# A change to a kernel

A Trainium2 kernel in raw Bass. Each change is traced through the code before it is run; then its result is given, and at the end why.

## The inputs

From the reference program:

~~~python
kernel_name = 'mk_gnn_preln_d2_gnn_r32_8db48f'
~~~

The reference program's inputs, by name, type and shape:

~~~text
x: float32 [625, 512]
src: int32 [10000]
dst: int32 [10000]
edge_type_3: int32 [10000]
node_type_3: int32 [625]
L0_gnn_W_rel: float32 [3, 512, 512]
L0_gnn_b_rel: float32 [3, 512]
L0_gnn_W_self: float32 [3, 512, 512]
L0_gnn_b_self: float32 [3, 512]
L1_gnn_W_qkv: float32 [1536, 512]
L1_gnn_b_qkv: float32 [1536]
L1_gnn_W_ff: float32 [512, 512]
L1_gnn_b_ff: float32 [512]
~~~

## The kernel

This version passes the check below. Parts that the changes do not touch are left out, as marked.

~~~python
from contextlib import ExitStack
import concourse.bass as bass
from concourse import mybir
F32 = mybir.dt.float32
F32R = mybir.dt.float32r
F16 = mybir.dt.float16
F8 = mybir.dt.float8e4
U32 = mybir.dt.uint32
I32 = mybir.dt.int32
ALU = mybir.AluOpType
ACT = mybir.ActivationFunctionType
AX = mybir.AxisListType
P = 128
# ... lines 14 to 16 left out
def gnn_kernel(nc, x_d, src_d, dst_d, etype_d, ntype_d, wrel_d, brel_d, wself_d, bself_d,
               wqkv_d, bqkv_d, wff_d, bff_d, out_d):
    N, D = x_d.shape
    E = src_d.shape[0]
    R = wrel_d.shape[0]
    T = wself_d.shape[0]
    DK = 64
    H = D // DK
    KD = D // P
    NT = -(-N // P)
    NP = NT * P
# ... lines 28 to 35 left out
    HALF = NP // 2
# ... lines 37 to 41 left out
    BROWS = 2 * BG + R + T
    NS, NPR = 3, 6
    assert (N, D, E, R, T) == (625, 512, 10000, 3, 3) and EC * EL == E
    with ExitStack() as ctx:
# ... lines 46 to 49 left out
        xs = sb("xs", [P, NT, D], F32)
        ident = sb("ident", [P, P], F32)
        ident_r = sb("ident_r", [P, P], F32R)
        ident16 = sb("ident16", [P, P], F16)
        bhl = sb("bhl", [BROWS, D], F32R)
# ... lines 55 to 64 left out
        cnt6 = sb("cnt6", [BROWS, NP], F32R)
# ... lines 66 to 83 left out
        neg_max = sb("neg_max", [P, NT, H], F32)
        denom = sb("denom", [P, NT, H], F32)
# ... lines 86 to 88 left out
        W_BYTES = 2 * KD * D * 4
        RAW_BYTES = KD * D * 4
        ctx.enter_context(nc.sbuf_tensor("arena", [P, 167936 // 4], F32))
        arena0 = nc.sbuf_base - 167936
        def place(name, offset, shape, dt):
            return nc.alloc_sbuf_tensor_at(name, shape, dt, offset=arena0 + offset)
# ... lines 95 to 97 left out
        o_r4 = o_raw + 2 * RAW_BYTES + 2048
        o_ss = o_r4 + 4 * 4 * D * 2 * 4
# ... lines 100 to 102 left out
        zT = [place("zT_even", o_z0, [P, 2, KD, NP], F32R), place("zT_odd", o_z1, [P, 2, KD, NP], F32R)]
        h2T = place("h2T", o_z1, [P, 2, KD, NP], F32R)
        w_hl = [place(f"w_hl{i}", o_w + i * W_BYTES, [P, 2, KD, D], F32R) for i in range(2)]
# ... lines 106 to 120 left out
        edges_f = place("edges_f", o_r4 + 58752, [EC, 3, EL], F32)
        below = place("below", o_r4 + 60256, [P, P], F32)
        ones = place("ones", o_r4 + 60768, [P, P], F32)
        bounds = place("bounds", o_r4 + 64000, [1, 3, 32], I32)
        bounds_f = place("bounds_f", o_r4 + 64384, [1, 4, 32], F32)
        tile_iota = place("tile_iota", o_r4 + 61280, [P, 8], F32)
        full = place("full", o_r4 + 61312, [P, NT], F32)
        above = place("above", o_r4 + 61344, [P, T, NT], F32)
        place_f = place("place_f", o_r4 + 61408, [P, NT, T], F32)
        place_n = place("place_n", o_r4 + 61472, [P, NT], F32)
        zero_rows = place("zero_rows", o_ss, [P, D], F32)
        mlog = place("mlog", o_r4 + 43136, [P, 2, 512], F32)
        self_sum = place("self_sum", o_ss, [P, NT, D], F32)
        in0 = place("in0", o_z0, [P, NT, D], F32)
        wqkvT = place("wqkvT", o_r4, [P, 2, KD, 3 * D], F32R)
        wffT = place("wffT", o_r4 + 49152, [P, 2, KD, D], F32R)
        q_st = place("q_st", o_z0, [P, H, NP], F32R)
# ... lines 138 to 153 stand in the diff
        s_edges = sem("s_edges")
        s_nodes = sem("s_nodes")
        s_x = sem("s_x")
        s_bias = sem("s_bias")
        s_b0 = sem("s_b0")
        s_bhi = sem("s_bhi")
        s_blo = sem("s_blo")
# ... lines 161 to 183 left out
        s_self = sem("s_self")
        s_var = sem("s_var")
        s_factor = sem("s_factor")
        s_std = sem("s_std")
# ... lines 188 to 191 left out
        s_wlo = sem("s_wlo")
        s_unit = sem("s_unit")
        s_uhi = sem("s_uhi")
        s_ufree = sem("s_ufree")
        s_gemm = sem("s_gemm")
        s_acc = sem("s_acc")
# ... lines 198 to 200 left out
        s_mask = sem("s_mask")
        s_qk = sem("s_qk")
        s_qhi = sem("s_qhi")
# ... lines 204 to 207 left out
        s_smax = sem("s_smax")
        s_exp = sem("s_exp")
        s_tr = sem("s_tr")
        s_pta = sem("s_pta")
        s_ptd = sem("s_ptd")
        s_pv = sem("s_pv")
        s_norm = sem("s_norm")
        s_rb = sem("s_rb")
        s_rsb = sem("s_rsb")
        s_msg = sem("s_msg")
        s_mhi = sem("s_mhi")
        s_mlo = sem("s_mlo")
        s_ff = sem("s_ff")
# ... lines 221 to 223 left out
        def z_units(r):
            return [("z", r, dt, half) for dt in range(KD) for half in range(2)]
        schedule = [("cnt", 0, 0), ("cnt", 1, 0)] + z_units(0) + z_units(1)
        for it in range(NT):
            schedule += [("gemm", 0, it), ("m", it, 0), ("m", it, 1)]
        schedule += z_units(2)
        wt_units = [("wt", g, kt) for g in range(3) for kt in range(KD)]
        for it in range(NT):
            schedule += [("gemm", 1, it)] + wt_units[3 * it:3 * it + 3]
        schedule += [("wt", 3, 0), ("wt", 3, 1)]
        for it in range(NT):
            schedule += [("gemm", 2, it), ("sum", it)]
            if it >= 2:
                schedule.append(("h2T", it - 2, 0))
            schedule.append(("ln", it))
            if it == 0:
# ... lines 240 to 247 stand in the diff
        pipe_side = {w: [] for w in range(NW)}
        pipe_side[PIPE_FROM] += [("turn", 0), ("turn", 1)]
        for t in range(SORTED):
            pipe_side[PIPE_FROM + t * PIPE_OVER // SORTED] += [("self", t)] + [("turn", t + 2)] * (t + 2 < SORTED)
# ... lines 252 to 255 left out
        act_units = [u for u in ring if u[0] in ("z", "wt", "h2T", "q", "k")]
        act_done = {u: n + 1 for n, u in enumerate(act_units)}
        m_units = [u for u in ring if u[0] == "m"]
        def m_cols(part):
            return (0, 4 * P) if part == 0 else (4 * P, P)
        TURN, PV, RB, FF, FF_STEP = 3.2, 2.8, 10.8, 2.2, 0.3
        placed = []
        for n in range(NT * H):
            placed += [(n, "score", n), (n + 0.1, "smax", n), (n + 0.7, "exp", n)]
        turn_at = [TURN + 4 * f / NT for f in range(NT * NT * H // 4)]
        for f, at in enumerate(turn_at):
            placed += [(at, "turn", f), (at + 0.1, "fill", f)]
        pv_at = [turn_at[((2 * n + 2) * NT - 1) // 4] + PV for n in range(NT * KD)]
        placed += [(pv_at[n // 2 * 2 + 1], "pv", n) for n in range(NT * KD)]
        for it in range(NT):
            msg_at = max(pv_at[(it + 1) * KD - 1], it * H + RB) + 0.1
            placed += [((it + 1) * H, "norm", it), (it * H + RB, "rb", it)]
            if it < NT - 1:
                placed += [(msg_at, "msg", it * KD + a) for a in range(KD)]
                placed += [(msg_at + FF + FF_STEP * kt, "ff", it * KD + kt) for kt in range(KD)]
                placed.append((msg_at + FF + FF_STEP * (KD - 1) + 0.1, "out", it))
            else:
                pair_at = [max(pv_at[it * KD + a // 2 * 2 + 1], it * H + RB) + 0.1 for a in range(KD)]
# ... lines 279 to 285 stand in the diff
        def pv_place(it, a):
            return banks[:, 4, a * P:(a + 1) * P] if it < NT - 1 else banks[:, a, 0:P]
        def split_count(n):
            return 4 * min(n, KD) + 2 * max(n - KD, 0)
# ... lines 290 to 295 left out
        def _(sp):
# ... lines 297 to 299 left out
            sp.dma_start(xs[:, 0:NT - 1, :], x_d[0:(NT - 1) * P, :].rearrange("(t p) d -> p t d", p=P)
                         ).then_inc(s_x, 16)
            sp.dma_start(xs[0:EVEN, NT - 1, :], x_d[(NT - 1) * P:(NT - 1) * P + EVEN, :]).then_inc(s_x, 16)
            sp.dma_start(xs[EVEN:LAST, NT - 1, :], x_d[(NT - 1) * P + EVEN:N, :]).then_inc(s_x, 16)
# ... lines 304 to 309 left out
            for half, (t0, t1) in enumerate(((0, 2), (2, SORTED))):
                sp.dma_start(hs[:, t0:t1, :], sorted_d[t0 * P:t1 * P, :].rearrange("(t p) d -> p t d", p=P)
                             ).then_inc(s_hs[half], 16)
            self_weights(1)
            self_weights(2)
            for q in range(R + 4):
# ... lines 316 to 319 left out
                if q >= 2 and q - 2 < R:
                    sp.wait_ge(s_wlo, KD * (q - 1))
                elif q >= 2:
                    sp.wait_ge(s_unit, number[("wt", q - 2 - R, KD - 1)] + 1)
# ... lines 324 to 339 left out
        def _(pool):
            nc.gpsimd.memset(ntype_i[:], 0).then_inc(s_fill, 1)
            nc.gpsimd.memset(xs[:, NT - 1, :], 0.0).then_inc(s_fill, 1)
            nc.gpsimd.memset(ident[:], 0.0).then_inc(s_fill, 1)
# ... lines 344 to 359 left out
            nc.gpsimd.tensor_copy(ident16[:], ident[:]).then_inc(s_fill, 1)
            nc.gpsimd.tensor_copy(ident_r[:], ident[:]).then_inc(s_ident, 1)
# ... lines 362 to 378 left out
            def weights_lo(q, kt):
                pool.wait_ge(s_whi, q + 1)
                nc.gpsimd.tensor_tensor(w_hl[q % 2][:, 1, kt], raw[q % 2][:, kt],
                                        w_hl[q % 2][:, 0, kt].bitcast(F32), ALU.subtract).then_inc(s_wlo, 1)
# ... lines 383 to 395 left out
            for it in range(NT):
                nc.gpsimd.indirect_dma_start(self_sum[:, it, :], None, self_d,
                                             bass.IndirectOffsetOnAxis(ap=place_u[:, it:it + 1], axis=0)
                                             ).then_inc(s_self, 16)
            for kt in range(KD):
                weights_lo(1, kt)
            for n, u in enumerate(m_units):
                _, it, part = u
                c0, cn = m_cols(part)
                pool.wait_ge(s_ln, n + 1)
                pool.wait_ge(s_ufree, number[u] + 1)
# ... lines 407 to 410 left out
            for it in range(NT):
                pool.wait_ge(s_bias, BIASES_IN)
                pool.wait_ge(s_y, it + 1)
                nc.gpsimd.tensor_tensor(xs[:, it, :], xs[:, it, :], bff_rows[:], ALU.add).then_inc(s_xb, 1)
            pool.wait_ge(s_xb, NT)
            for n, (a, hh) in enumerate(KCOPY_POOL):
                pool.wait_ge(s_qk, split_count(a + 1))
                if n:
                    pool.wait_ge(s_kcl, n)
                me, other = 64 * hh, 64 - 64 * hh
                nc.gpsimd.tensor_copy(k_lo[other:other + 64, 2 * a + hh, :],
                                      k_lo[me:me + 64, 2 * a + hh, :].bitcast(F32)).then_inc(s_kcl, 1)
            pool.wait_ge(s_kcl, len(KCOPY_POOL))
            for n in range(NT * KD):
                it, a = divmod(n, KD)
                pool.wait_ge(s_mhi, n + 1)
# ... lines 427 to 429 left out
        def _(act):
# ... lines 431 to 438 left out
            for g in range(3):
                act.dma_start(b_raw[g * BG:g * BG + R, :], brel_d).then_inc(s_bias, 16)
                act.dma_start(b_raw[g * BG + R:g * BG + R + T, :], bself_d).then_inc(s_bias, 16)
            def weights_hi(q):
# ... lines 443 to 445 left out
                else:
                    act.wait_ge(s_gemm, q - 1)
                nc.scalar.activation(w_hl[q % 2][:, 0], raw[q % 2][:], ACT.Copy).then_inc(s_whi, 1)
            def standard_deviation(layer, t0, t1, count):
                act.wait_ge(s_var, count)
                nc.scalar.activation(rstd[:, layer, t0:t1, 0], mv[:, layer, t0:t1, 1], ACT.Sqrt,
                                     bias=eps_c[:]).then_inc(s_std, 1)
            def store_window(w):
                act.wait_ge(s_slot, G * (w + 1))
                nc.scalar.activation(adjT[:, :, :, w * WIN:(w + 1) * WIN],
                                     banks[:, w % 2, 0:NT * R * WIN].rearrange("p (t r i) -> p t r i", t=NT, r=R),
                                     ACT.Copy).then_inc(s_adj, 1)
# ... lines 458 to 460 left out
            act.dma_start(sorted_d.rearrange("(t p) d -> p t d", p=P),
                          zero_rows[:].unsqueeze(1).broadcast_to([P, SORTED, D])).then_inc(s_zero, 16)
# ... lines 463 to 465 left out
            def rows0(it):
                nc.scalar.activation(in0[:, it, :], xs[:, it, :], ACT.Relu, bias=shift[:, 0, it:it + 1],
                                     scale=rstd[:, 0, it, 1:2]).then_inc(s_y0, 1)
            def h16_hi(it):
                act.wait_ge(s_y0, it + 1)
                nc.scalar.activation(h16[:, 0, it, :], in0[:, it, :], ACT.Copy).then_inc(s_h16hi, 1)
            for it in range(NT):
                rows0(it)
            act.dma_start(bv_rows[:], bqkv_d[2 * D:3 * D].partition_broadcast(P)).then_inc(s_bias, 16)
            act.dma_start(bff_rows[:], bff_d.partition_broadcast(P)).then_inc(s_bias, 16)
            def unit_part(u):
                kind = u[0]
                if kind not in ("z", "wt", "h2T", "q", "k"):
                    return
                act.wait_ge(s_unit, number[u] + 1)
                if kind == "h2T":
                    it = u[1]
                    ins = nc.scalar.activation(h2T[:, 0, :, it * P:(it + 1) * P],
                                               bank(u).rearrange("p (k i) -> p k i", k=KD), ACT.Relu)
                elif kind == "z":
                    _, r, dt, half = u
                    if u == ("z", 0, 0, 0):
                        act.wait_ge(s_h16lo, NT)
                    if u == ("z", 1, 0, 0):
                        act.wait_ge(s_kept, 16 * SORTED)
                    ins = nc.scalar.activation(zT[r % 2][:, 0, dt, half * HALF:(half + 1) * HALF],
                                               bank(u)[:, 0:HALF], ACT.Copy)
                elif kind == "wt":
                    _, g, kt = u
                    if u == ("wt", 0, 0):
                        act.wait_ge(s_mask, len(m_units))
                    to = wqkvT[:, 0, kt, g * D:(g + 1) * D] if g < 3 else wffT[:, 0, kt, :]
                    ins = nc.scalar.activation(to, bank(u), ACT.Copy)
                else:
                    _, a, half = u
                    n = a if kind == "k" else KD + a
                    if n == 0:
# ... lines 503 to 509 stand in the diff
            def pipe_copy(u):
                kind, t = u
                act.wait_ge(s_pipe, pipe_no[u] + 1)
                if kind == "turn":
# ... lines 514 to 516 left out
                    ins = nc.scalar.activation(to, pipe_bank(u).rearrange("p (k i) -> p k i", k=KD), ACT.Copy)
                else:
                    ins = nc.scalar.activation(hs[:, t, :], pipe_bank(u), ACT.Copy)
                ins.then_inc(s_pcopy, 1)
            for w in range(NW):
# ... lines 522 to 524 left out
                    store_window(w)
                if w == 4:
                    act.wait_ge(s_bias, BIASES_IN)
                    nc.scalar.activation(bhl[:], b_raw, ACT.Copy).then_inc(s_bhi, 1)
                if 9 <= w < 9 + NT:
# ... lines 530 to 536 stand in the diff
                    cn = m_cols(u[2])[1]
                    act.wait_ge(s_mc, n_ln + 1)
                    if n_ln >= 2:
                        act.wait_ge(s_mask, n_ln - 1)
                    nc.scalar.activation(mlog[:, n_ln % 2, 0:cn], mcount[:, n_ln % 2, 0:cn], ACT.Ln
                                         ).then_inc(s_ln, 1)
                    n_ln += 1
                    continue
                if u[0] == "ln":
# ... lines 546 to 548 left out
                    if it >= 2:
                        act.wait_ge(s_unit, number[("h2T", it - 2, 0)] + 1)
                    nc.scalar.activation(ybuf[:, it % 2, :], xs[:, it, :], ACT.Identity, bias=shift[:, 1, it:it + 1],
                                         scale=rstd[:, 1, it, 1:2]).then_inc(s_y, 1)
                    if it == NT - 1:
                        nc.scalar.activation(warm[:, 1:2], eps_c[:], ACT.Exp)
                    continue
                if u[0] in ("gemm", "sum"):
                    continue
                unit_part(u)
                if u[0] == "k" and u[2] == 1:
                    a = u[1]
                    for hh in range(2):
                        me, other = 64 * hh, 64 - 64 * hh
                        act.wait_ge(s_qk, 4 * a + hh + 1)
                        nc.scalar.activation(k_hi[other:other + 64, 2 * a + hh, :],
                                             k_hi[me:me + 64, 2 * a + hh, :].bitcast(F32), ACT.Copy
                                             ).then_inc(s_kcp, 1)
                if u[0] == "q" and u[2] == 1:
                    a = u[1]
# ... lines 569 to 605 stand in the diff
            def chain(ins):
                links[0] += 1
                ins.then_inc(s_chain, 1)
                dve.wait_ge(s_chain, links[0])
            nc.vector.memset(b_raw, 0.0).then_inc(s_b0, 1)
# ... lines 611 to 615 left out
            chain(nc.vector.tensor_scalar(tiles_i[:, 0, :], edges_i[:, 0, :], 7, None, ALU.arith_shift_right))
            nc.vector.scalar_tensor_tensor(out=edges_f[:, 1, :], in0=tiles_i[:, 1, :], scalar=float(KEYS - WIN),
                                           in1=edges_i[:, 1, :], op0=ALU.mult, op1=ALU.add)
            chain(nc.vector.scalar_tensor_tensor(out=edges_f[:, 2, :], in0=tiles_i[:, 0, :], scalar=float(R),
                                                 in1=edges_i[:, 2, :], op0=ALU.mult, op1=ALU.add))
            def statistics(layer, it):
                chain(nc.vector.bn_stats(stats[:, it, :], xs[:, it, :]))
                return nc.vector.bn_aggr(mv[:, layer, it, :], stats[:, it, :])
# ... lines 624 to 639 left out
            nc.vector.scalar_tensor_tensor(out=edges_f[:, 0, :], in0=tiles_i[:, 0, :], scalar=-float(P),
                                           in1=edges_i[:, 0, :], op0=ALU.mult, op1=ALU.add).then_inc(s_keys, 1)
            nc.vector.tensor_scalar(edges_f[:, 1, :], edges_f[:, 1, :], 1.0, None, ALU.add).then_inc(s_keys, 1)
# ... lines 643 to 704 left out
            def factors(layer, t0, t1):
                chain(nc.vector.reciprocal(rstd[:, layer, t0:t1, 1], rstd[:, layer, t0:t1, 0]))
                nc.vector.scalar_tensor_tensor(out=shift[:, layer, t0:t1], in0=mv[:, layer, t0:t1, 0], scalar=-1.0,
                                               in1=rstd[:, layer, t0:t1, 1], op0=ALU.mult, op1=ALU.mult
                                               ).then_inc(s_factor, 1)
# ... lines 710 to 745 left out
            def unit_part(u):
                kind = u[0]
                b = bank(u)
                dve.wait_ge(s_unit, number[u] + 1)
                if u in act_done:
                    dve.wait_ge(s_uhi, act_done[u])
                if kind == "h2T":
# ... lines 753 to 756 left out
                    ).then_inc(s_ufree, 1)
                elif kind == "cnt":
                    half = u[1]
# ... lines 760 to 762 left out
                    nc.vector.tensor_tensor(cnt6[lo_rows, cols], b[lo_rows, 0:HALF],
                                            cnt6[lo_rows, cols].bitcast(F32), ALU.subtract).then_inc(s_ufree, 1)
                elif kind == "z":
                    _, r, dt, half = u
                    cols = slice(half * HALF, (half + 1) * HALF)
                    nc.vector.tensor_tensor(zT[r % 2][:, 1, dt, cols], b[:, 0:HALF],
                                            zT[r % 2][:, 0, dt, cols].bitcast(F32), ALU.subtract
                                            ).then_inc(s_ufree, 1)
                elif kind == "wt":
                    _, g, kt = u
                    to = (lambda part: wqkvT[:, part, kt, g * D:(g + 1) * D]) if g < 3 else \
                         (lambda part: wffT[:, part, kt, :])
                    nc.vector.tensor_tensor(to(1), b, to(0).bitcast(F32), ALU.subtract).then_inc(s_ufree, 1)
                elif kind == "m":
                    _, it, part = u
# ... lines 778 to 783 left out
                    nc.vector.tensor_scalar(mask_add[:, it, c0:c0 + cn], b[:, 0:cn], 0.0, BIG,
                                            ALU.is_equal, ALU.mult).then_inc(s_ufree, 1)
                elif kind == "v":
                    jt = u[1]
                    dve.wait_ge(s_bias, BIASES_IN)
# ... lines 789 to 802 stand in the diff
                    nc.vector.tensor_tensor(q_st[other:other + 64, 2 * a + hh, :], f[me:me + 64],
# ... lines 804 to 810 stand in the diff
                for hh in range(2):
                    me = 64 * hh
                    dve.wait_ge(s_qk, 4 * a + hh + 1)
                    nc.vector.tensor_tensor(k_lo[me:me + 64, 2 * a + hh, :], f[me:me + 64],
                                            k_hi[me:me + 64, 2 * a + hh, :].bitcast(F32), ALU.subtract
                                            ).then_inc(s_qk, 1)
                    if (a, hh) in KCOPY_DVE:
                        other = 64 - 64 * hh
                        dve.wait_ge(s_qk, 4 * a + hh + 3)
                        nc.vector.tensor_copy(k_lo[other:other + 64, 2 * a + hh, :],
                                              k_lo[me:me + 64, 2 * a + hh, :].bitcast(F32)).then_inc(s_kcd, 1)
            dve.wait_ge(s_keys, PICKED)
            dve.wait_ge(s_fill, 11)
            chain(nc.vector.tensor_scalar(picked_row[:], picked[:, 0, :], 1.0, None, ALU.add))
# ... lines 825 to 833 left out
            ins.then_inc(s_var, 1)
            dve.wait_ge(s_fill, FILLS)
            sorted_places()
            dve.wait_ge(s_std, 1)
# ... lines 838 to 844 left out
            for w in range(NW):
# ... lines 846 to 852 left out
                if w == 8:
                    biases()
                if w == 10:
                    dve.wait_ge(s_bhi, 1)
# ... lines 857 to 880 stand in the diff
                    dve.wait_ge(s_mask, 2 * (it + 1))
                    if n >= NS:
# ... lines 883 to 893 stand in the diff
                        dve.wait_ge(s_pv, (4 * n + 3 - NT * H) // (2 * NT) + 1)
                    nc.vector.tensor_copy(pT[:, 4 * n % (NT * H):4 * n % (NT * H) + 4, :],
                                          banks[:, 5 + n % 2, :].rearrange("p (s i) -> p s i", s=4)
                                          ).then_inc(s_ptd, 1)
                elif kind == "norm":
                    dve.wait_ge(s_exp, H * (n + 1))
                    if n >= 1:
                        dve.wait_ge(s_rb, n)
                    chain(nc.vector.reciprocal(recip[:, n % 2, :], denom[:, n, :]))
                    chain(nc.vector.scalar_tensor_tensor(out=norm[:], in0=neg_max[:, n, :], scalar=BIG / 2,
                                                         in1=recip[:, n % 2, :], op0=ALU.is_lt, op1=ALU.mult))
                    spread = norm[:].unsqueeze(2).broadcast_to([P, H, DK])
                    chain(nc.vector.tensor_copy(norm_hl[:, 0], spread))
                    nc.vector.tensor_tensor(norm_hl[:, 1], spread, norm_hl[:, 0].bitcast(F32),
                                            ALU.subtract).then_inc(s_norm, 1)
                elif kind == "msg":
                    it, a = divmod(n, KD)
                    if it == NT - 1:
                        dve.wait_ge(s_pv, n + 1)
                    elif a == 0:
                        dve.wait_ge(s_pv, KD * (it + 1))
                    if a == 0:
                        dve.wait_ge(s_rsb, it + 1)
                    if it >= 1:
                        dve.wait_ge(s_mlo, n + 1 - KD)
                    nc.vector.tensor_tensor(msg_f[:, a], pv_place(it, a), r_sb[:, a],
                                            ALU.mult).then_inc(s_msg, 1)
                elif kind == "out":
                    dve.wait_ge(s_ff, n + 1)
                    dve.wait_ge(s_xb, n + 1)
                    if n >= 2:
# ... lines 925 to 930 stand in the diff
            PASSES = ((0, 0), (0, 1), (1, 0))
            pe.wait_ge(s_fill, 4)
            pe.wait_ge(s_keys, 2)
            for k in range(2):
                ins = mm(banks[0:NW, 2, k * EC:(k + 1) * EC], chunk_mm[:, k:k + 1].broadcast_to([EC, NW]),
                         ident[0:EC, 0:EC], start=(k == 0), stop=True, skip_group_check=True)
            ins.then_inc(s_prep, 1)
            pe.wait_ge(s_keys, WINDOW_CHUNKS)
            mm(banks[0:EC, 3, 64:64 + NW], win_c[:, 2:3].broadcast_to([NW, EC]), ident[0:NW, 0:NW], start=True,
               stop=True, skip_group_check=True).then_inc(s_prep, 1)
            pe.wait_ge(s_keys, PICK)
            for k in range(2):
                ins = mm(banks[0:EL, 4, k * NW * G:(k + 1) * NW * G], edges_f[:, k, :],
                         pick[:].rearrange("c w k -> c (w k)"), start=(k == 0), stop=True, skip_group_check=True)
            ins.then_inc(s_prep, 1)
            for k, col in enumerate((2, 1)):
                mm(banks[0:1, 3, k * NW:(k + 1) * NW], win_c[:, col:col + 1], ident[0:NW, 0:NW],
# ... lines 948 to 954 left out
            nc.tensor.transpose(banks[:, 4, 400:400 + NT], ntype_f[:], ident[0:NT, 0:NT]).then_inc(s_prep, 1)
# ... lines 956 to 958 left out
            def first_chunks(w):
                if w >= 2:
                    pe.wait_ge(s_adj, w - 1)
                for k in range(G):
                    pe.wait_ge(s_hot, w * G + k + 1)
                    mm(banks[:, w % 2, 0:KEYS], row_hot[:, w % 2, k, :], key_hot[:, w % 2, k, :],
                       start=(k == 0), stop=True, skip_group_check=True).then_inc(s_slot, 1)
# ... lines 966 to 975 left out
            def all_chunks():
                with pe.If(widest > G):
                    pe.wait_ge(s_adj, NW)
                    for w in range(NW):
# ... lines 980 to 982 left out
                        mm(banks[:, w % 2, 500:501], ident16[:], ident16[:, 0:1], start=True, stop=True,
                           skip_group_check=True)
                        with pe.Fori(0, count, F):
                            pe.wait_ge(s_further, pe.snap(filled, min_val=1, max_val=1 << 20))
                            pe.reg_add(filled, filled, F)
                            for k in range(F):
                                mm(banks[:, w % 2, 0:KEYS], further_row[:, k, :], further_key[:, k, :],
                                   start=False, stop=True, skip_group_check=True).then_inc(s_taken, 1)
                        mm(banks[:, w % 2, 500:501], ident16[:], ident16[:, 0:1], start=False, stop=True,
                           skip_group_check=True).then_inc(s_again, 1)
# ... lines 993 to 1009 left out
            def take_bank(u):
                if number[u] == 0:
                    pe.wait_ge(s_keys, BIASES)
                if number[u] >= 3:
                    pe.wait_ge(s_ufree, number[u] - 2)
            def unit(u):
# ... lines 1016 to 1024 left out
                elif kind == "cnt":
                    half = u[1]
# ... lines 1027 to 1032 left out
                    for it in range(NT):
                        a, z = max(it * P, half * HALF), min((it + 1) * P, (half + 1) * HALF)
                        if a < z:
                            mm(b[0:BROWS, a - half * HALF:z - half * HALF], mask6[:, it, :],
                               ident16[:, a - it * P:z - it * P], start=(a == half * HALF), stop=False,
                               skip_group_check=True)
# ... lines 1039 to 1047 left out
                elif kind == "z":
                    _, r, dt, half = u
# ... lines 1050 to 1054 left out
                    def add(adj, pick, start, stop):
                        for n, (p, jt) in enumerate(pick):
                            ins = mm(b[:, 0:HALF], h16[:, p, jt, feats], adj[:, jt, r, cols],
                                     start=(start and n == 0), stop=(stop and n == len(pick) - 1),
                                     skip_group_check=True)
# ... lines 1060 to 1064 left out
                elif kind == "m":
                    _, it, part = u
                    tiles = range(4) if part == 0 else range(4, NT)
                    items = [(r, jt) for jt in tiles for r in range(R)]
                    def add(adj, pick, start, stop):
                        for n, (r, jt) in enumerate(pick):
                            rows = (jt - tiles[0]) * P
                            ins = mm(b[:, rows:rows + P], adj[:, jt, r, it * P:(it + 1) * P], ident16[:],
                                     start=(start and n == 0), stop=(stop and n == len(pick) - 1),
                                     skip_group_check=True)
# ... lines 1075 to 1079 left out
                elif kind == "wt":
                    _, g, kt = u
# ... lines 1082 to 1086 left out
                elif kind in ("q", "k"):
                    _, a, half = u
                    o = (0 if kind == "q" else D) + a * P
                    if u == ("k", 0, 0):
                        pe.wait_ge(s_ufree, number[("h2T", NT - 1, 0)] + 1)
# ... lines 1092 to 1098 left out
                else:
                    pe.wait_ge(s_ufree, number[("h2T", u[1], 0)] + 1)
                    ins = gemm(b, h2T, u[1], wqkvT, 2 * D, D)
                ins.then_inc(s_unit, 1)
            def gemm(to, lhs, it, weights, c0, cn, start=True):
                n = 0
                for kt in range(KD):
                    for pl, pw in PASSES:
                        ins = mm(to, lhs[:, pl, kt, it * P:(it + 1) * P], weights[:, pw, kt, c0:c0 + cn],
                                 start=(start and n == 0), stop=(n == 3 * KD - 1), skip_group_check=True)
                        n += 1
                return ins
            for w in range(NW):
                if w:
                    first_chunks(w)
                if w == 2:
# ... lines 1115 to 1117 left out
                    _, offsets = nc.values_load_multi_w_load_instructions(
                        tile_off_i[0:1, 0:SORTED], engines=(pe.engine,), min_val=0, max_val=(T - 1) * KD * D,
                        skip_runtime_bounds_check_because="the vector engine worked them out")
                for u in pipe_side[w]:
                    pipe_unit(u)
                if w == 6:
                    pe.wait_ge(s_bias, BIASES_IN)
# ... lines 1125 to 1152 stand in the diff
                        pe.wait_ge(s_qk, split_count(KD + n // 2 + 1))
                        pe.wait_ge(s_qhi, 2 * (n // 2 + 1))
                    if n == 0:
                        pe.wait_ge(s_kcp, 2 * KD)
                        pe.wait_ge(s_kcl, len(KCOPY_POOL))
                        pe.wait_ge(s_kcd, len(KCOPY_DVE))
                    if n >= 2:
                        pe.wait_ge(s_smax, n - 1)
                    for half in range(2):
                        cols = slice(half * HALF, (half + 1) * HALF)
                        for p, k in enumerate((k_hi, k_lo)):
                            ins = mm(banks[:, 2 * (n % 2) + half, 0:HALF], q_st[:, h, it * P:(it + 1) * P],
                                     k[:, h, cols], start=(p == 0), stop=(p == 1))
                    ins.then_inc(s_sc, 1)
                elif kind == "turn":
                    pe.wait_ge(s_exp, (4 * n + 3) // NT + 1)
                    if n == 0:
                        pe.wait_ge(s_ufree, len(ring))
                    if n >= 2:
                        pe.wait_ge(s_pta if n % 2 == 0 else s_ptd, n // 2)
# ... lines 1173 to 1179 stand in the diff
                    f = ((2 * n + 2) * NT - 1) // 4
                    pe.wait_ge(s_pta, (f + 2) // 2)
                    pe.wait_ge(s_ptd, (f + 1) // 2)
                    if a == 0 and it == NT - 1:
                        pe.wait_ge(s_smax, NT * H)
                    elif a == 0 and it >= 1:
                        pe.wait_ge(s_msg, KD * it)
                    for jt in range(NT):
                        for hh in range(2):
                            s = ((2 * n + hh) * NT + jt) % (NT * H)
                            h = 2 * a + hh
                            ins = mm(pv_place(it, a)[64 * hh:64 * hh + 64],
                                     v_sb[:, jt, h * DK:(h + 1) * DK], pT[:, s, :],
                                     start=(jt == 0), stop=(jt == NT - 1), skip_group_check=True)
                    ins.then_inc(s_pv, 1)
                elif kind == "rb":
# ... lines 1196 to 1200 left out
                    for a in range(KD):
                        for p in range(2):
                            ins = mm(banks[:, 7, a * P:(a + 1) * P],
                                     norm_hl[:, p, 2 * a:2 * a + 2, :].rearrange("p h d -> p (h d)"),
                                     ident_r[:], start=(a == 0 and p == 0), stop=(p == 1), skip_group_check=True)
                    ins.then_inc(s_rb, 1)
                elif kind == "ff":
                    it, kt = divmod(n, KD)
                    pe.wait_ge(s_mlo, n + 1)
                    if kt == 0:
                        pe.wait_ge(s_rsb, it + 1)
                    for k, (pl, pw) in enumerate(PASSES):
                        ins = mm(banks[:, 7, :], msgT[:, it % 2, pl, kt, :], wffT[:, pw, kt, :],
                                 start=(kt == 0 and k == 0), stop=(kt == KD - 1 and k == len(PASSES) - 1),
# ... lines 1215 to 1220 stand in the diff
        skip_runtime_bounds_check_because="the vector engine clamped them")
    return values
INPUTS = ["x", "src", "dst", "edge_type_3", "node_type_3", "L0_gnn_W_rel", "L0_gnn_b_rel", "L0_gnn_W_self",
          "L0_gnn_b_self", "L1_gnn_W_qkv", "L1_gnn_b_qkv", "L1_gnn_W_ff", "L1_gnn_b_ff"]
def kernel(**inputs):
# ... lines 1226 to 1230 left out
    for name in INPUTS:
        a = np.ascontiguousarray(inputs[name])
        arrays[f"in_{name}_dram"] = a
        args.append(nc.dram_tensor(f"in_{name}_dram", a.shape, mybir.dt.from_np(a.dtype), kind="ExternalInput").ap())
    shape = inputs["x"].shape
    args.append(nc.dram_tensor("out_0_dram", shape, F32, kind="ExternalOutput").ap())
# ... lines 1237 to 1239 left out
~~~

## The check

Each version is built for the chip and then run in the instruction-level simulator with its race detector on. The run must end, and the outputs must be finite and agree with the reference within bounds. A version can fail by a data race, a semaphore race, a deadlock, NaN or inf, wrong values, a read of memory that it has not written, or a refusal by the build. The simulator fills memory that was never written with NaN and refuses most reads of bytes that still belong to an earlier tile.

## Change 1, to the kernel above

~~~diff
--- before.py
+++ after.py
@@ -138,16 +138,16 @@
         k_hi = place("k_hi", o_z0 + 20480, [P, H, NP], F32R)
         k_lo = place("k_lo", o_z0 + 40960, [P, H, NP], F32R)
         v_sb = place("v_sb", o_z0 + 61440, [P, NT, D], F32)
-        qk_f = place("qk_f", o_ss, [P, 2, NP], F32)
-        s_sb = place("s_sb", o_r4, [P, NS, NP], F32)
-        p_sb = place("p_sb", o_r4 + 7680, [P, NPR, NP], F32)
+        qk_f = [place(f"qk_f{i}", o_ss + 2560 * (1 - i), [P, NP], F32) for i in range(2)]
+        s_sb = [place(f"s_sb{i}", o_ss + 2560 * (3, 2, 1)[i], [P, NP], F32) for i in range(NS)]
+        p_sb = [place(f"p_sb{i}", o_r4 + 2048 + 6144 * i, [P, NP], F32) for i in range(NPR)]
         pT = place("pT", o_z1, [P, NT * H, P], F32)
-        msg_f = place("msg_f", o_r4 + 23040, [P, KD, P], F32)
-        r_sb = place("r_sb", o_r4 + 25088, [P, KD, P], F32)
-        msgT = place("msgT", o_r4 + 27136, [P, 2, 2, KD, P], F32R)
+        msg_f = place("msg_f", o_r4, [P, KD, P], F32)
+        r_sb = place("r_sb", o_r4 + 4608, [P, KD, P], F32)
+        msgT = place("msgT", o_r4 + 35328, [P, 2, 2, KD, P], F32R)
         sorted_d = nc.dram_tensor("sorted_rows", [SP, D], F32, kind="Internal").ap()
         self_d = nc.dram_tensor("self_rows", [SP, D], F32, kind="Internal").ap()
-        norm_hl = place("norm_hl", o_r4 + 35328, [P, 2, H, DK], F32R)
+        norm_hl = place("norm_hl", o_r4 + 43520, [P, 2, H, DK], F32R)
         banks = ctx.enter_context(nc.psum_tensor("banks", [P, 8, 512], F32))
         s_fill = sem("s_fill")
         s_ident = sem("s_ident")
@@ -240,8 +240,11 @@
                 schedule += [("wt", 3, 2), ("wt", 3, 3)]
         schedule += [("v", 0, 0), ("v", 1, 0), ("h2T", 3, 0), ("v", 2, 0), ("h2T", 4, 0), ("v", 3, 0), ("v", 4, 0)]
         schedule += [("k", a, half) for a in range(KD) for half in range(2)]
-        schedule += [("q", a, half) for a in range(KD) for half in range(2)]
-        ring = [u for u in schedule if u[0] not in ("gemm", "sum", "ln")]
+        for a in range(KD):
+            schedule += [("q", a, 0), ("q", a, 1)]
+            if a in (1, 2):
+                schedule.append(("scores", a - 1))
+        ring = [u for u in schedule if u[0] not in ("gemm", "sum", "ln", "scores")]
         number = {u: n for n, u in enumerate(ring)}
         def bank(u):
             return banks[:, 5 + number[u] % 3, :]
@@ -279,7 +282,8 @@
                 placed += [(pair_at[a], "msg", it * KD + a) for a in range(KD)]
                 placed += [(pair_at[-1] + FF_STEP * kt, "ff", it * KD + kt) for kt in range(KD)]
                 placed.append((pair_at[-1] + FF_STEP * KD, "out", it))
-        attention = [(kind, n) for _, kind, n in sorted(placed, key=lambda step: step[0])]
+        placed = sorted(placed, key=lambda step: step[0])
+        attention = [[(kind, n) for at, kind, n in placed if a <= at < b] for a, b in ((0, 2), (2, TURN), (TURN, 1e9))]
         KCOPY = [(a, hh) for a in range(KD) for hh in range(2)]
         KCOPY_DVE = [(a, 1) for a in range(KD - 2, KD)]
         KCOPY_POOL = [c for c in KCOPY if c not in KCOPY_DVE]
@@ -503,7 +507,7 @@
                         act.wait_ge(s_keys, BIASES)
                     if n >= 2:
                         act.wait_ge(s_qk, split_count(n - 1))
-                    ins = nc.scalar.activation(qk_f[:, n % 2, half * HALF:(half + 1) * HALF], bank(u)[:, 0:HALF],
+                    ins = nc.scalar.activation(qk_f[n % 2][:, half * HALF:(half + 1) * HALF], bank(u)[:, 0:HALF],
                                                ACT.Identity, bias=bqk[:, n:n + 1],
                                                scale=-SCALE if kind == "q" else 1.0)
                 ins.then_inc(s_uhi, 1)
@@ -530,7 +534,39 @@
                     h16_hi(w - 9)
             weights_hi(0)
             n_ln = 0
+            def attend(kind, n):
+                if kind == "exp":
+                    it, h = divmod(n, H)
+                    act.wait_ge(s_smax, n + 1)
+                    if n >= NPR:
+                        act.wait_ge(s_tr, -(-(n - NPR + 1) * NT // 4))
+                    nc.scalar.activation(p_sb[n % NPR][:], s_sb[n % NS][:], ACT.Exp, scale=-1.0,
+                                         bias=neg_max[:, it, h:h + 1],
+                                         accum_out=denom[:, it, h:h + 1]).then_inc(s_exp, 1)
+                elif kind == "fill" and n % 2 == 0:
+                    act.wait_ge(s_tr, n + 1)
+                    if 4 * n + 3 >= NT * H:
+                        act.wait_ge(s_pv, (4 * n + 3 - NT * H) // (2 * NT) + 1)
+                    nc.scalar.activation(pT[:, 4 * n % (NT * H):4 * n % (NT * H) + 4, :],
+                                         banks[:, 5 + n % 2, :].rearrange("p (s i) -> p s i", s=4), ACT.Copy
+                                         ).then_inc(s_pta, 1)
+                elif kind == "rb":
+                    act.wait_ge(s_rb, n + 1)
+                    if n >= 1:
+                        act.wait_ge(s_msg, KD * n)
+                    nc.scalar.activation(r_sb[:], banks[:, 7, :].rearrange("p (a i) -> p a i", a=KD), ACT.Copy
+                                         ).then_inc(s_rsb, 1)
+                elif kind == "msg":
+                    it, a = divmod(n, KD)
+                    act.wait_ge(s_msg, n + 1)
+                    if it >= 2:
+                        act.wait_ge(s_ff, it - 1)
+                    nc.scalar.activation(msgT[:, it % 2, 0, a], msg_f[:, a], ACT.Copy).then_inc(s_mhi, 1)
             for u in schedule:
+                if u[0] == "scores":
+                    for step in attention[u[1]]:
+                        attend(*step)
+                    continue
                 if u in (("z", 1, 0, 0), ("z", 2, 0, 0)):
                     weights_hi(u[1])
                 if u[0] == "m":
@@ -569,37 +605,10 @@
                     act.wait_ge(s_uhi, act_done[u])
                     for hh in range(2):
                         me = 64 * hh
-                        nc.scalar.activation(q_st[me:me + 64, 2 * a + hh, :], qk_f[me:me + 64, (KD + a) % 2, :],
+                        nc.scalar.activation(q_st[me:me + 64, 2 * a + hh, :], qk_f[(KD + a) % 2][me:me + 64, :],
                                              ACT.Copy).then_inc(s_qhi, 1)
-            for step in attention:
-                kind, n = step
-                if kind == "exp":
-                    it, h = divmod(n, H)
-                    act.wait_ge(s_smax, n + 1)
-                    if n >= NPR:
-                        act.wait_ge(s_tr, -(-(n - NPR + 1) * NT // 4))
-                    nc.scalar.activation(p_sb[:, n % NPR, :], s_sb[:, n % NS, :], ACT.Exp, scale=-1.0,
-                                         bias=neg_max[:, it, h:h + 1],
-                                         accum_out=denom[:, it, h:h + 1]).then_inc(s_exp, 1)
-                elif kind == "fill" and n % 2 == 0:
-                    act.wait_ge(s_tr, n + 1)
-                    if 4 * n + 3 >= NT * H:
-                        act.wait_ge(s_pv, (4 * n + 3 - NT * H) // (2 * NT) + 1)
-                    nc.scalar.activation(pT[:, 4 * n % (NT * H):4 * n % (NT * H) + 4, :],
-                                         banks[:, 5 + n % 2, :].rearrange("p (s i) -> p s i", s=4), ACT.Copy
-                                         ).then_inc(s_pta, 1)
-                elif kind == "rb":
-                    act.wait_ge(s_rb, n + 1)
-                    if n >= 1:
-                        act.wait_ge(s_msg, KD * n)
-                    nc.scalar.activation(r_sb[:], banks[:, 7, :].rearrange("p (a i) -> p a i", a=KD), ACT.Copy
-                                         ).then_inc(s_rsb, 1)
-                elif kind == "msg":
-                    it, a = divmod(n, KD)
-                    act.wait_ge(s_msg, n + 1)
-                    if it >= 2:
-                        act.wait_ge(s_ff, it - 1)
-                    nc.scalar.activation(msgT[:, it % 2, 0, a], msg_f[:, a], ACT.Copy).then_inc(s_mhi, 1)
+            for step in attention[2]:
+                attend(*step)
         @block.vector
         def _(dve):
             links = [0]
@@ -789,14 +798,14 @@
                     nc.vector.tensor_tensor(v_sb[:, jt, :], b, bv_rows[:], ALU.add).then_inc(s_ufree, 1)
                 elif kind == "q":
                     nc.vector.engine_nop().then_inc(s_ufree, 1)
-                    if u[2] == 1 and u[1] < KD - 1:
+                    if u[2] == 1:
                         split_q(u[1])
                 else:
                     nc.vector.engine_nop().then_inc(s_ufree, 1)
                     if u[2] == 1:
                         split_k(u[1])
             def split_q(a):
-                f = qk_f[:, (KD + a) % 2, :]
+                f = qk_f[(KD + a) % 2][:, :]
                 for hh in range(2):
                     me, other = 64 * hh, 64 - 64 * hh
                     dve.wait_ge(s_qhi, 2 * a + hh + 1)
@@ -804,7 +813,7 @@
                                             q_st[me:me + 64, 2 * a + hh, :].bitcast(F32), ALU.subtract
                                             ).then_inc(s_qk, 1)
             def split_k(a):
-                f = qk_f[:, a % 2, :]
+                f = qk_f[a % 2][:, :]
                 for hh in range(2):
                     me = 64 * hh
                     nc.vector.tensor_copy(k_hi[me:me + 64, 2 * a + hh, :], f[me:me + 64]).then_inc(s_qk, 1)
@@ -857,24 +866,7 @@
                     nc.vector.tensor_tensor(bhl[BG:BG + R + T, :], b_raw[BG:BG + R + T, :],
                                             bhl[BG:BG + R + T, :].bitcast(F32), ALU.subtract).then_inc(s_blo, 1)
             all_groups()
-            for u in schedule:
-                if u[0] == "sum":
-                    it = u[1]
-                    dve.wait_ge(s_self, 16 * NT)
-                    dve.wait_ge(s_acc, it + 1)
-                    chain(nc.vector.tensor_tensor(self_sum[:, it, :], banks[:, it, :], self_sum[:, it, :],
-                                                  ALU.add))
-                    chain(nc.vector.scalar_tensor_tensor(out=xs[:, it, :], in0=self_sum[:, it, :], scalar=0.0,
-                                                         in1=xs[:, it, :], op0=ALU.max, op1=ALU.add))
-                    statistics(1, it).then_inc(s_var, 1)
-                elif u[0] == "ln":
-                    it = u[1]
-                    dve.wait_ge(s_std, 2 + it)
-                    factors(1, it, it + 1)
-                elif u[0] != "gemm":
-                    unit_part(u)
-            for step in attention:
-                kind, n = step
+            def attend(kind, n):
                 if kind == "smax":
                     it, h = divmod(n, H)
                     dve.wait_ge(s_sc, n + 1)
@@ -883,11 +875,9 @@
                         dve.wait_ge(s_exp, n - NS + 1)
                     c = 2 * (n % 2)
                     nc.vector.tensor_tensor_reduce(
-                        s_sb[:, n % NS, :].rearrange("p (a j) -> p a j", a=2), banks[:, c:c + 2, 0:HALF],
+                        s_sb[n % NS][:].rearrange("p (a j) -> p a j", a=2), banks[:, c:c + 2, 0:HALF],
                         mask_add[:, it, :].rearrange("p (a j) -> p a j", a=2), 1.0, 3.0e38, ALU.add, ALU.min,
                         neg_max[:, it, h:h + 1]).then_inc(s_smax, 1)
-                    if n == 1:
-                        split_q(KD - 1)
                 elif kind == "fill" and n % 2 == 1:
                     dve.wait_ge(s_tr, n + 1)
                     if 4 * n + 3 >= NT * H:
@@ -925,6 +915,28 @@
                         dve.wait_ge(s_out[n % 2], 16 * (n // 2))
                     nc.vector.tensor_tensor(ybuf[:, n % 2, :], banks[:, 7, :], xs[:, n, :], ALU.add
                                             ).then_inc(s_fin, 1)
+            for u in schedule:
+                if u[0] == "scores":
+                    for step in attention[u[1]]:
+                        attend(*step)
+                    continue
+                if u[0] == "sum":
+                    it = u[1]
+                    dve.wait_ge(s_self, 16 * NT)
+                    dve.wait_ge(s_acc, it + 1)
+                    chain(nc.vector.tensor_tensor(self_sum[:, it, :], banks[:, it, :], self_sum[:, it, :],
+                                                  ALU.add))
+                    chain(nc.vector.scalar_tensor_tensor(out=xs[:, it, :], in0=self_sum[:, it, :], scalar=0.0,
+                                                         in1=xs[:, it, :], op0=ALU.max, op1=ALU.add))
+                    statistics(1, it).then_inc(s_var, 1)
+                elif u[0] == "ln":
+                    it = u[1]
+                    dve.wait_ge(s_std, 2 + it)
+                    factors(1, it, it + 1)
+                elif u[0] != "gemm":
+                    unit_part(u)
+            for step in attention[2]:
+                attend(*step)
         @block.tensor
         def _(pe):
             mm = nc.tensor.matmul
@@ -1125,28 +1137,7 @@
                     nc.tensor.transpose(banks[:, 5, 0:3 * KD], bqkv_r[:], ident[0:3 * KD, 0:3 * KD]
                                         ).then_inc(s_prep, 1)
             all_chunks()
-            for u in schedule:
-                if u[0] in ("sum", "ln"):
-                    continue
-                if u[0] != "gemm":
-                    unit(u)
-                    continue
-                _, r, it = u
-                if it == 0:
-                    pe.wait_ge(s_wlo, KD * (r + 1))
-                    pe.wait_ge(s_ufree, number[("z", r, KD - 1, 1)] + 1)
-                if r == 0:
-                    if it == 0:
-                        pe.wait_ge(s_blo, 1)
-                    mm(banks[:, it, :], cnt6[:, it * P:(it + 1) * P], bhl[:], start=True, stop=False,
-                       skip_group_check=True)
-                ins = gemm(banks[:, it, :], zT[r % 2], it, w_hl[r % 2], 0, D, start=False)
-                if r == R - 1:
-                    ins.then_inc(s_acc, 1)
-                elif it == NT - 1:
-                    ins.then_inc(s_gemm, 1)
-            for step in attention:
-                kind, n = step
+            def attend(kind, n):
                 if kind == "score":
                     it, h = divmod(n, H)
                     if n < H and n % 2 == 0:
@@ -1173,7 +1164,7 @@
                     for i in range(4):
                         h, jt = divmod(4 * n + i, NT)
                         ins = nc.tensor.transpose(banks[:, 5 + n % 2, i * P:(i + 1) * P],
-                                                  p_sb[:, h % NPR, jt * P:(jt + 1) * P], ident[:])
+                                                  p_sb[h % NPR][:, jt * P:(jt + 1) * P], ident[:])
                     ins.then_inc(s_tr, 1)
                 elif kind == "pv":
                     it, a = divmod(n, KD)
@@ -1215,6 +1206,32 @@
                                  skip_group_check=True)
                     if kt == KD - 1:
                         ins.then_inc(s_ff, 1)
+            for u in schedule:
+                if u[0] == "scores":
+                    for step in attention[u[1]]:
+                        attend(*step)
+                    continue
+                if u[0] in ("sum", "ln"):
+                    continue
+                if u[0] != "gemm":
+                    unit(u)
+                    continue
+                _, r, it = u
+                if it == 0:
+                    pe.wait_ge(s_wlo, KD * (r + 1))
+                    pe.wait_ge(s_ufree, number[("z", r, KD - 1, 1)] + 1)
+                if r == 0:
+                    if it == 0:
+                        pe.wait_ge(s_blo, 1)
+                    mm(banks[:, it, :], cnt6[:, it * P:(it + 1) * P], bhl[:], start=True, stop=False,
+                       skip_group_check=True)
+                ins = gemm(banks[:, it, :], zT[r % 2], it, w_hl[r % 2], 0, D, start=False)
+                if r == R - 1:
+                    ins.then_inc(s_acc, 1)
+                elif it == NT - 1:
+                    ins.then_inc(s_gemm, 1)
+            for step in attention[2]:
+                attend(*step)
 def load_bounds(eng, nc, bounds, row, nw, last):
     _, values = nc.values_load_multi_w_load_instructions(
         bounds[0:1, row, 0:nw], engines=(eng.engine,), min_val=0, max_val=last,
~~~

### Trace

1. Hunks in diff order.
 - Placements: `qk_f`, `s_sb`, `p_sb` become lists of [P, NP] tensors; `msg_f`, `r_sb`, `msgT`, `norm_hl` move inside the `o_r4` region.
 - Schedule: `("scores", 0)` enters after q a=1 and `("scores", 1)` after q a=2; `ring` filters them out.
 - `attention` becomes three lists cut at 2 and TURN=3.2.
 - ACT: `qk_f` indexing, `attend` as a function, calls from the schedule, remainder afterwards.
 - DVE: `split_q` for every a, `split_q(KD - 1)` removed from smax 1, `attend` moved, same insertion.
 - PE: `attend` moved, `p_sb` indexing, same insertion.

2. Contents of the lists. NT=5, H=8, KD=4. Score n sits at n, smax at n+0.1, exp at n+0.7. List 0 [0,2) is score 0, smax 0, exp 0, score 1, smax 1, exp 1. List 1 [2,3.2) is score 2, smax 2, exp 2, score 3, smax 3. `turn_at[0]` equals 3.2, so turn 0 and exp 3 (3.7) fall in list 2. The sort precedes the cut, so nothing is dropped or reordered. The earliest norm is at 8 and every msg, rb, pv and ff is later, so all of these are in list 2.

3. Byte map of `o_r4`. `wqkvT` is [2, 4, 1536] of 4 bytes, 49152 in all, in rows of 6144: q columns 0..2048, k 2048..4096, v 4096..6144. `p_sb[i]` covers 2048+6144i to 4608+6144i, that is the k columns and 512 bytes of v; the last ends at 35328. q columns are untouched by every i, 0 to 5. `msg_f` is 0..2048, `r_sb` 4608..6656, `msgT` 35328..43520, `norm_hl` 43520..47616. None overlaps another, and `wffT` starts at 49152.

4. Can exp 0 write `p_sb[0]` while a k or v gemm still reads those bytes? exp waits `s_smax`, n+1; smax waits `s_sc`, n+1; score 0 follows all v and k units on PE. The Trainium skill's TensorE page states that matmuls start and complete in program order, so `s_sc` reaching 1 means those reads ended. The q gemms of a=2 and 3 that follow read only q columns. The early exps touch indices 0, 1, 2 only, and step 3 shows these disjoint from q.

5. Do the four moved buffers hit q columns still being read? `norm_hl` covers part of plane 1, kt 3 q columns. Norm 0 waits `s_exp` 8, hence score 7, which is in list 2 after q a=3 on PE. `r_sb` covers 512 bytes of the kt 1 q columns; its write waits `s_rb`, issued on PE after all q units. `msg_f` waits `s_pv`, and `msgT` follows `s_msg`. Every one hangs on a PE increment later than the last q gemm.

6. Byte map of `o_ss`. `qk_f[0]` is 2560..5120, `qk_f[1]` 0..2560; `s_sb[0]` 7680..10240, `s_sb[1]` 5120..7680, `s_sb[2]` 2560..5120. All lie inside the 10240 bytes of `self_sum`, last used by DVE in chained sums before the last `ln`. But `s_sb[2]` is exactly `qk_f[0]`. Is `qk_f[0]` still needed when smax 2 writes it? q unit a uses index (4+a)%2: a=2 uses 0 and a=3 uses 1. List 1 comes after q a=2, so the last tenant of `qk_f[0]` is a=2.

7. Readers of that last tenant. ACT copies both halves to `q_st` with `s_qhi` increments 5 and 6; `split_q(2)` waits `s_qhi` 2a+hh+1, namely 5 and 6, before its two subtractions. These stand on DVE just before smax 2. So ACT's reads and writes are ordered through that wait. The remaining pair is a DVE read followed by a DVE write. `s_sc` 3 does not cover `split_q(2)`, since score 2 waits only `split_count(6)`=20. However the skill's VectorE page says the next op does not start until the eight-stage pipe empties, and both the read and the write are of the same in-order stream; the stale case it warns of is read-after-write. The read precedes the overwrite.

8. Is `qk_f[1]` hit for a=3? No `s_sb` reaches below 2560. ACT's write for n=7 waits `split_count(6)`=16+4=20, meaning `split_q(1)` finished with the old contents, and `split_q(1)` itself waited for ACT's `q_st` copies.

9. Inputs of early scores. Score 0 waits `s_qk` 18 and `s_qhi` 2: q a=0 complete, with `s_kcp` 8, `s_kcl` 6, `s_kcd` 2 for k. Score 1 uses h=1 of the same a. Score 2 waits 20 and 4: a=1. Score 3 uses h=3, same a. Score 6, in list 2, waits 24 and 8, now met by `split_q(3)` inside `unit_part`. Other heads of `q_st` being written meanwhile are disjoint bytes.

10. Deadlock. PE order: q1, score 0, score 1, q2, score 2, score 3, q3, list 2. Score 2 needs smax 1 (`s_smax` n-1=1), which DVE issues before q2. Score 3 needs 2, met by smax 1. q(2,0) needs q(0,1) freed and q(2,1) needs q(1,0), both DVE nops earlier than smax 0. smax 3 needs `s_exp` 1, from exp 0 before q2 on ACT. ACT's q(2,0) needs `split_count(5)`=18. Pool's k copies need only s_qk 16 at most and earlier `s_y`. At the end of list 1, PE q(3,0) needs q(1,1) freed. Could turn 0 stall? It waits `s_ufree` at `len(ring)`, reached after q(3,1) on DVE, before list 2 there. No cycle appears.

11. PSUM. Scores use banks 0..3 and ring units 5..7, so interleaving shares no bank. Banks 0..3 were last read by the DVE sums, behind the `h2T` waits that v and k units keep. Turns use banks 5 and 6 only after all ring frees.

12. `pT` aliases `h2T` at `o_z1`. Fills are in list 2 and wait `s_tr`, whose transposes follow q a=3 on PE. That ordering holds.

13. Python and operands. `number` and `act_done` come from the filtered ring. All three schedule loops handle "scores". Names inside each `attend` are assigned from n. `split_q` reads `f[me:me+64]` and `q_st[me:me+64]`, both inputs in the same quadrant. `s_sb[..][:].rearrange` gives [P, 2, 320], matching the banks view.

14. Weighing. The riskiest access is smax 2 writing `s_sb[2]` over `qk_f[0]`; `dve.wait_ge(s_qhi, 2 * a + hh + 1)` in `split_q(2)` closes it against ACT, and DVE order closes it against the subtraction. Omitted placements could in principle lie under the new `s_sb`, though `self_sum` already filled that span. The forecast is a pass.

Verdict before the run: it passes the check (chance of passing: 83 in 100).

### Result

The version failed with a data race.

~~~text
RaceCondition: Single-core race (core 0)
WRITE(s_sb2_97) without proper synchronization with prior op READ(qk_f0_93) which is DVE instruction #347, but this WRITE is only synchronized with DVE instructions through #344.
Prior Instruction I-2487 : DVE TensorTensor wait:S[s_qhi]>=5 out=[dt.float32r@q_st_89_set+330240:[[5120, 64], [1, 640]]] in=[dt.float32@qk_f0_93_set:[[640, 64], [1, 640]], dt.float32@q_st_89_set+2560:[[5120, 64], [1, 640]]] op=AluOpType.subtract  update:S[s_qk]++1
Current Instruction I-2492 : DVE TENSOR_TENSOR_REDUCE_ADD_MIN wait:S[s_mask]>=2 out=[dt.float32@s_sb2_97_set:[[640, 128], [1, 640]], dt.float32@neg_max_set+2:[[40, 128], [1, 1]]] in=[dt.float32@banks_set:[[4096, 128], [512, 2], [1, 320]], dt.float32@mask_add_set:[[3200, 128], [1, 640]], 300000000000000000000000000000000000000, 1] isa_opcode=174 verify=True op_name=TENSOR_TENSOR_REDUCE_ADD_MIN rd1_en=True subdim=0 shape=CustomDveShape.TTSS imm2=0.0 row=2 perf_max=0 stateful=False 
~~~

## Trying a fix

The message pairs the WRITE of `s_sb2` by smax 2 with the READ of `qk_f0` by DVE instruction #347, waiting `s_qhi` >= 5: the first subtraction of `split_q(2)`. The write is synchronized only through DVE #344. The new placements put both tensors at `o_ss + 2560`, bytes 2560 to 5120. Step 7 named this pair but let DVE queue order close it; that order does not prove the read complete. `s_sc` 3 proves only `split_count(6)` = 20 on `s_qk`, while the two subtractions raise it to 21 and 22. The repair must make smax 2 wait for 22, `split_count(KD + 3)`. Waiting there keeps the early scores and the compact placement. The other `s_sb` buffers miss both `qk_f` buffers, and later `s_sb[2]` writes follow this wait.

~~~diff
--- before.py
+++ after.py
@@ -874,4 +874,6 @@
                     if n >= NS:
                         dve.wait_ge(s_exp, n - NS + 1)
+                    if n == 2:
+                        dve.wait_ge(s_qk, split_count(KD + 3))
                     c = 2 * (n % 2)
                     nc.vector.tensor_tensor_reduce(
~~~

The wait counts 16 increments from k and 6 from q a=0 to 2, so both reads of `qk_f[0]` have completed before smax 2 writes. All 22 increments stand earlier in the DVE stream, and their `s_qhi` waits are met by ACT before its list 1, so no deadlock arises. `split_q(3)` increments only after this wait. The remaining risk is another alias among the moved buffers or a left-out placement; the recounted byte maps make that unlikely. Chance of passing: 88 in 100.

The patched version passed the check.

The run confirms that waiting for `s_qk` 22 before smax 2 removes the race, and that no other fault shows under this check; the patched version was not run on a chip. The patch cures the fault: the wait covers both subtractions of `split_q(2)`. It gives up only the issue of smax 2 before they complete. The early scores and the new placements stay, and no other printed place needs the same wait.

## Why change 1 failed

The deciding rule is the message's: program order on DVE does not by itself order a later write behind an earlier read. Before the change `s_sb` lay at `o_r4`, apart from `qk_f`.

Chip harm is unclear and not run. The Trainium skill's VectorE page measures stale same-engine read-after-write, not this write-after-read. The hh=1 subtraction also reads `qk_f[0]`, with no DVE instruction between it and smax 2. By that page's model, though, smax 2 is held: its SBUF input `mask_add` starts in quadrant 0, while the hh=1 subtraction's first input starts at partition 64, in quadrant 2. A held instruction starts only when every earlier Vector instruction has finished, so if the model holds, the wait may change nothing on a chip beyond making the order explicit, which the check requires.

The trace in hindsight. Step 7 went wrong. It saw that `s_sc` 3 does not cover `split_q(2)`, then closed the pair with the claim that the next op does not start until the eight-stage pipe empties. That took a drain as ordering. The same section of the VectorE page calls it "not a data-visibility fence" and adds that an op not held starts earlier, so the claim, made without asking whether smax 2 is held, cannot close the pair. The check also wants a semaphore.

The code gave a hint, though in cases where DVE reads its own result: DVE's `chain` waits on its own `s_chain`, and DVE waits `s_qk` at `4 * a + hh + 3` before it copies its own `k_lo`. Comparing the 20 that score 2 waits for with the 22 reached after `split_q(2)` would have shown the missing wait before the run. Step 14 repeated the error with "DVE order closes it against the subtraction".

Step 10 has a small slip: "Score 2 needs smax 1". `pe.wait_ge(s_smax, n - 1)` at n = 2 asks for count 1, which smax 0 supplies; score 3 likewise asks for 2, which smax 1 supplies. The absence of a cycle there is unaffected.

To carry over. When a placement change lays a new buffer over one that the same engine has just read, look for a semaphore wait that covers that read's completion, directly or through another engine that waited for it. Under this check, issue order on VectorE does not by itself order a later write behind an earlier read, and the drain after each op is not a visibility fence.
